# A change to a kernel

A Trainium2 kernel in raw Bass. Each change is traced through the code before it is run; then its result is given, and at the end why.

## The inputs

The reference program's inputs, by name, type and shape:

~~~text
x: float32 [3125, 128]
src: int32 [100000]
dst: int32 [100000]
edge_attr_64: float32 [100000, 64]
L0_gnn_W1a: float32 [128, 256]
L0_gnn_b1a: float32 [256]
L0_gnn_W2a: float32 [256, 256]
L0_gnn_b2a: float32 [256]
L0_gnn_W1b: float32 [256, 256]
L0_gnn_b1b: float32 [256]
L0_gnn_W2b: float32 [256, 128]
L0_gnn_b2b: float32 [128]
L1_gnn_W1: float32 [128, 256]
L1_gnn_att_l1: float32 [4, 64]
L1_gnn_att_r1: float32 [4, 64]
L1_gnn_b1: float32 [256]
L1_gnn_W2: float32 [256, 128]
L1_gnn_att_l2: float32 [4, 32]
L1_gnn_att_r2: float32 [4, 32]
L1_gnn_b2: float32 [128]
L2_gnn_gcn_w: float32 [4, 128, 128]
L2_gnn_gcn_b: float32 [4, 128]
L2_gnn_gru_w_ih: float32 [4, 384, 128]
L2_gnn_gru_w_hh: float32 [4, 384, 128]
L2_gnn_gru_b_ih: float32 [4, 384]
L2_gnn_gru_b_hh: float32 [4, 384]
L3_gnn_W1: float32 [64, 128]
L3_gnn_b1: float32 [128]
L3_gnn_W2: float32 [128, 128]
L3_gnn_b2: float32 [128]
L3_gnn_W3: float32 [128, 128]
L3_gnn_b3: float32 [128]
L3_gnn_W4: float32 [128, 128]
L3_gnn_b4: float32 [128]
~~~

## The kernel

This version passes the check below. Parts that the changes do not touch are left out, as marked.

~~~python
from contextlib import ExitStack
import concourse.bass as bass
from concourse import mybir
P = 128
N_NODES = 3125
NT = -(-N_NODES // P)
NP = NT * P
E = 100000
STEP = 2 * P
NC = -(-E // STEP) * 2
EP = NC * P
PAD_DST = 4095
# ... lines 13 to 23 left out
I32 = mybir.dt.int32
# ... lines 25 to 28 left out
ds = bass.ds
BIG = 1.0e30
ROUND = 8388608.0
def rows(ap, t, n=1):
    return ap[ds(t * P, n * P), :].rearrange("(n p) w -> p n w", p=P)
class Mem:
# ... lines 35 to 40 left out
    def sb(self, name, shape, dt=F32):
        return self.ctx.enter_context(self.nc.sbuf_tensor(name + self.tag, shape, dt))
    def ps(self, name, shape, dt=F32):
        return self.ctx.enter_context(self.nc.psum_tensor(name + self.tag, shape, dt))
    def sem(self, name):
        self.sems.append(self.nc.alloc_semaphore(name + self.tag))
        return self.sems[-1]
# ... lines 48 to 52 left out
def make_constants(nc, K, D):
    with ExitStack() as ctx:
        m = Mem(nc, ctx)
        dst = m.sb("a_dst", [P, NC], I32)
# ... lines 57 to 61 left out
        rowi = m.sb("a_rowi", [1, NT + 1], I32)
        tiles = m.sb("a_tiles", [1, NT + 1])
        pcount = m.ps("a_pcount", [P, NT + 1])
        loaded, ready, counted, summed = (m.sem(f"a_{n}") for n in ("loaded", "ready", "counted", "summed"))
        with nc.Block() as block:
            @block.sync
            def _(sp):
                sp.dma_start(dst[:, :], D["dst_pc"]).then_inc(loaded, 16)
# ... lines 70 to 78 left out
            def _(dve):
# ... lines 80 to 82 left out
                dve.tensor_copy(dstf[:, :], dst[:, :])
                dve.drain()
                for t in range(1, NT + 1):
                    dve.tensor_scalar(junk[:, :], dstf[:, :], float(t * P), 0.0, ALU.is_lt, ALU.add,
# ... lines 87 to 100 left out
                dve.tensor_tensor(row[:, :], row[:, :], tiles[:, :], ALU.add)
# ... lines 102 to 108 left out
def build_counts(nc, K, D):
    BK = -(-NP // BANK)
    with ExitStack() as ctx:
        m = Mem(nc, ctx)
        dst = m.sb("b_dst", [P, NC], I32)
        src = m.sb("b_src", [P, NC], I32)
        dstf = m.sb("b_dstf", [P, NC + 4 * NT])
        srcf = m.sb("b_srcf", [P, NC + 4 * NT])
# ... lines 117 to 123 left out
        loaded, ready, picked, used, closed, moved, diag, stored = (
            m.sem(f"b_{n}") for n in ("loaded", "ready", "picked", "used", "closed", "moved", "diag", "stored"))
        width = [min(BANK, NP - j * BANK) for j in range(BK)]
        def bounds(eng, t):
            lo = eng.value_load(K["bounds"][0:1, ds(t, 1)], min_val=0, max_val=NC // 2 + NT)
            hi = eng.value_load(K["bounds"][0:1, ds(t + 1, 1)], min_val=1, max_val=NC // 2 + NT)
            return lo, hi
        with nc.Block() as block:
            @block.sync
            def _(sp):
                sp.dma_start(dst[:, :], D["dst_pc"]).then_inc(loaded, 16)
                sp.dma_start(src[:, :], D["src_pc"]).then_inc(loaded, 16)
                with sp.Fori(0, NT) as t:
                    sp.wait_ge(diag, t + 1)
                    sp.dma_start(D["counts"][ds(t * P, P), :], arow[:, :]).then_inc(stored, 16)
# ... lines 139 to 144 left out
            def _(dve):
# ... lines 146 to 150 left out
                dve.tensor_copy(dstf[:, 2 * NT:2 * NT + NC], dst[:, :])
                dve.tensor_copy(srcf[:, 2 * NT:2 * NT + NC], src[:, :])
                dve.drain().then_inc(ready, 1)
                with dve.Fori(0, NT) as t:
                    lo, hi = bounds(dve, t)
                    with dve.Fori(lo, hi) as n:
                        for b in range(2):
                            c = dve.snap((n - t + NT) * 2 + b)
                            dve.wait_ge(used, n * 2 + b + 1)
                            dve.tensor_scalar(pick_dst[:, b, :], lane[:, ds(t * P, P)],
                                              dstf[:, ds(c, 1)], None, ALU.is_equal)
                            dve.tensor_scalar(pick_src[:, b, :], lane[:, :],
                                              srcf[:, ds(c, 1)], None, ALU.is_equal).then_inc(picked, 1)
                    dve.wait_ge(moved, (t + 1) * BK + 1)
                    block_ = arow[:, ds(t * P, P)]
                    dve.tensor_tensor(block_, block_, K["identb"][:, :], ALU.add).then_inc(diag, 1)
            @block.scalar
            def _(act):
                act.sem_inc(moved, 1)
                act.sem_inc(stored, 16)
                with act.Fori(0, NT) as t:
# ... lines 172 to 177 left out
            def _(pe):
                pe.wait_ge(ready, 2)
                with pe.Fori(0, NT) as t:
# ... lines 181 to 185 left out
                    with pe.Fori(lo, hi) as n:
# ... lines 187 to 197 left out
def load_counts(nc, K, D, AT, outdeg=None):
    RB = 5
    with ExitStack() as ctx:
# ... lines 201 to 206 left out
        loaded = [m.sem(f"c_loaded{u}") for u in range(GT)]
        ready, turned_in, act_out, dve_out, free = (m.sem(f"c_{n}") for n in ("ready", "turned", "act_out", "dve_out", "free"))
        with nc.Block() as block:
            @block.sync
            def _(sp):
                with sp.Fori(0, NG) as g:
                    for u in range(GT):
                        sp.wait_ge(free, g * GT + u + 1)
                        sp.dma_start(arows[:, u, :], D["counts"][ds((g * GT + u) * P, P), :]).then_inc(loaded[u], 16)
            @block.tensor
            def _(pe):
# ... lines 218 to 220 left out
                with pe.Fori(0, NG) as g:
# ... lines 222 to 241 left out
            def move(eng, copy, first, out, per):
                with eng.Fori(0, NG) as g:
                    for u in range(GT):
                        for r in range(first, 5, 2):
                            eng.wait_ge(turned_in, (g * GT + u) * 5 + r + 1)
                            copy(AT[:, r * RB:(r + 1) * RB, ds((g * GT + u) * P, P)], turned[r][:, :, :]).then_inc(out, 1)
# ... lines 248 to 252 left out
            def _(dve):
# ... lines 254 to 259 left out
                if outdeg is not None:
                    dve.wait_ge(ready, 2)
                    dve.tensor_scalar(outdeg[:, :], pdeg[:, :], -1.0, None, ALU.add)
                    dve.drain()
def split_rows(nc, source, width, parts, scale=None):
    with ExitStack() as ctx:
# ... lines 266 to 268 left out
        loaded = [m.sem(f"s_loaded{b}") for b in range(NB)]
        hi, rest, mid, rest2, lo = (m.sem(f"s_{n}") for n in ("hi", "rest", "mid", "rest2", "lo"))
        with nc.Block() as block:
            @block.sync
            def _(sp):
                for g in range(NG):
                    if g >= NB:
                        sp.wait_ge(lo, g - NB + 1)
                    sp.dma_start(stage[:, g % NB, :, :], rows(source, g * GT, GT)).then_inc(loaded[g % NB], 16)
# ... lines 278 to 291 left out
            def _(dve):
                for g in range(NG):
                    part = [parts[:, k, g * GT:(g + 1) * GT, :] for k in range(SPLIT)]
                    s = stage[:, g % NB, :, :]
                    if scale is not None:
                        dve.wait_ge(loaded[g % NB], 16 * (g // NB + 1))
                        dve.tensor_tensor(s, s, scale[:, g * GT:(g + 1) * GT].unsqueeze(2).broadcast_to([P, GT, width]),
                                          ALU.mult).then_inc(rest, 1)
# ... lines 300 to 305 left out
def sum_neighbours(pe, AT, parts, banks, f, g, half):
    for j in range(NT):
        for k in range(SPLIT):
            mm = pe.matmul(banks, parts[:, k, j, f * P:(f + 1) * P], AT[:, j, ds(g * GW + half * HW, HW)],
                           start=(j == 0 and k == 0), stop=(j == NT - 1 and k == SPLIT - 1))
    return mm
def norm_stats(dve, y, stats, mv, n):
# ... lines 313 to 318 left out
    dve.tensor_scalar(mv[:, 0:n, 1], mv[:, 0:n, 1], 1e-5, None, ALU.add)
    return dve.drain()
def norm_apply(dve, y, mv, n):
    dve.reciprocal(mv[:, 0:n, 1], mv[:, 0:n, 1])
    dve.drain()
    for u in range(n):
        dve.tensor_scalar(y[:, u, :], y[:, u, :], mv[:, u, 0:1], mv[:, u, 1:2], ALU.subtract, ALU.mult)
    return dve.drain()
def gin_conv(nc, K, D, AT, tag, source, fb, w1, b1, w2, b2, ow, target, residual):
    with ExitStack() as ctx:
        m = Mem(nc, ctx)
        parts = m.sb(f"{tag}_parts", [P, SPLIT, NT, fb * P], BF16)
        split_rows(nc, source, fb * P, parts)
# ... lines 332 to 341 left out
        weights, resid, summed, sums_out, hidden, hidden_out, made, taken, var, dev, done, stored = (
            m.sem(f"{tag}_{n}") for n in ("weights", "resid", "summed", "sums_out", "hidden", "hidden_out", "made",
                                          "taken", "var", "dev", "done", "stored"))
        NS = 2 * fb
        with nc.Block() as block:
            @block.sync
            def _(sp):
# ... lines 349 to 353 left out
                with sp.Fori(0, NG) as g:
# ... lines 355 to 358 left out
                    sp.dma_start(rows(target, g * GT, GT), y[:, :, :]).then_inc(stored, 16)
                sp.wait_ge(stored, 16 * NG + 16)
            @block.tensor
            def _(pe):
                pe.wait_ge(weights, 64)
                with pe.Fori(0, NG) as g:
# ... lines 365 to 384 left out
            def _(act):
                act.wait_ge(weights, 64)
                with act.Fori(0, NG) as g:
# ... lines 388 to 396 left out
            def _(dve):
                dve.sem_inc(taken, 1)
                dve.wait_ge(weights, 64)
                with dve.Fori(0, NG) as g:
                    if residual is not None:
                        dve.wait_ge(resid, g * 16 + 16)
                        dve.tensor_tensor(y[:, :, :], y[:, :, :], b2s[:, :].unsqueeze(1).broadcast_to([P, GT, ow]), ALU.add)
# ... lines 404 to 410 left out
                    for u in range(GT):
                        dve.wait_ge(made, g * GT + u + 1)
                        dve.tensor_tensor(y[:, u, :], pa[u % 4][:, 0:ow], b2s[:, :] if residual is None else y[:, u, :],
                                          ALU.add).then_inc(taken, 1)
# ... lines 415 to 421 left out
HEADS = 4
# ... lines 423 to 429 left out
def attention(nc, K, D, source, fin, w, att_l, att_r, bias, ch, target, elu):
# ... lines 431 to 434 left out
    with ExitStack() as ctx:
# ... lines 436 to 441 left out
        with ExitStack() as ctx2:
# ... lines 443 to 453 left out
            weights, loaded, turned, xt_out, free, xwt_made, xwt_out, xw_made, xw_out, al_made, al_out, ones_in, ar_made = (
                m2.sem(f"t_{n}") for n in ("weights", "loaded", "turned", "xt_out", "free", "xwt_made", "xwt_out",
                                           "xw_made", "xw_out", "al_made", "al_out", "ones_in", "ar_made"))
            NTURN = FB * 2
            with nc.Block() as block:
                @block.sync
                def _(sp):
# ... lines 461 to 464 left out
                    with sp.Fori(0, NG) as g:
                        sp.wait_ge(turned, g * GT * FB + 1)
                        sp.dma_start(x[:, :, :], rows(source, g * GT, GT)).then_inc(loaded, 16)
                @block.tensor
                def _(pe):
# ... lines 470 to 472 left out
                    with pe.Fori(0, NG) as g:
# ... lines 474 to 510 left out
                def _(act):
                    act.sem_inc(xwt_out, 2)
                    with act.Fori(0, NG) as g:
                        for hb in range(HB):
                            for half in range(2):
                                i = hb * 2 + half
                                act.wait_ge(xwt_made, g * 2 * HB + i + 1)
                                act.activation(xwt[:, hb, ds(g * GW + half * HW, HW)], pxt[i % 2][:, 0:HW],
# ... lines 519 to 524 left out
                def _(dve):
# ... lines 526 to 531 left out
                    with dve.Fori(0, NG) as g:
# ... lines 533 to 539 left out
                        for u in range(GT):
                            dve.wait_ge(xw_made, g * GT + u + 2)
                            dve.tensor_copy(xw[:, ds(g * GT + u, 1), :, 0:ch],
# ... lines 543 to 558 left out
        (loaded, query_in, scored, sigmoid, maxed, exps, weighted, turned, turned_out, applied, taken,
         low, low_exp, done, stored, act_passed, pool_passed, sp_passed) = (
            m.sem(f"t_{n}") for n in ("loaded", "query_in", "scored", "sigmoid", "maxed", "exps",
                                      "weighted", "turned", "turned_out", "applied", "taken", "low", "low_exp", "done",
                                      "stored", "act_passed", "pool_passed", "sp_passed"))
        def stages(eng, rounds, early, score, apply, weigh, finish, settle):
            def panels(t, last):
                for h in range(HEADS):
                    ahead = None if last and h + 3 >= HEADS else (t + (h + 3) // HEADS, (h + 3) % HEADS)
                    rounds((t, h), ahead, None if last else (t + 1, h))
# ... lines 569 to 572 left out
                    if ahead:
                        score(*ahead)
# ... lines 575 to 585 left out
            with eng.Fori(0, NT - 1) as t:
# ... lines 587 to 599 left out
        with nc.Block() as block:
            @block.sync
            def _(sp):
                sp.sem_inc(loaded, 16)
                def load(t):
# ... lines 605 to 609 left out
                    sp.dma_start(counts[:, ds(slot, 1), :],
                                 D["counts"][ds(row, P), :].rearrange("p (o s) -> p o s", o=1)).then_inc(loaded, 16)
                def store(t):
                    sp.wait_ge(done, t + 2)
                    sp.dma_start(target[ds(t * P, P), :], out[:, :]).then_inc(stored, 16)
                load(0)
                with sp.Fori(0, NT - 1) as t:
# ... lines 617 to 621 left out
            def _(pool):
                def weigh(t, h):
# ... lines 624 to 626 left out
                    pool.tensor_tensor(panel[h][:, :], panel[h][:, :],
                                       counts[:, ds(t % 2, 1), :].rearrange("p o s -> p (o s)"), ALU.mult).then_inc(weighted, 1)
# ... lines 629 to 668 left out
            def _(act):
                act.sem_inc(sigmoid, 2)
                act.sem_inc(turned_out, 2)
                def take_query(t, h):
                    hb = h // per
                    act.activation(query[:, h % 2, :].unsqueeze(1), xwt[:, hb:hb + 1, ds(t * P, P)],
# ... lines 675 to 708 left out
            def _(dve):
# ... lines 710 to 716 left out
                def score(t, h):
                    n = t * HEADS + h
                    if h == 0:
                        dve.wait_ge(loaded, t * 16 + 32)
                        dve.tensor_scalar(absent[:, :], counts[:, ds(t % 2, 1), :].rearrange("p o s -> p (o s)"),
                                          0.0, -BIG, ALU.is_equal, ALU.mult)
                    dve.wait_ge(sigmoid, n * ROUNDS + ROUNDS + 2)
                    dve.scalar_tensor_tensor(out=panel[h][:, :], in0=al[:, h, :],
                                             scalar=ar[:, ds(t, 1), h:h + 1].rearrange("p o h -> p (o h)"),
                                             in1=panel[h][:, :], op0=ALU.add, op1=ALU.mult)
                    dve.drain()
                    dve.tensor_tensor_reduce(panel[h][:, :], panel[h][:, :], absent[:, :], 1.0, -FAR, ALU.add, ALU.max,
                                             top[:, h, 0:1])
                    dve.drain()
                    dve.scalar_tensor_tensor(out=panel[h][:, :], in0=panel[h][:, :], scalar=0.2, in1=panel[h][:, :],
                                             op0=ALU.mult, op1=ALU.max)
                    dve.scalar_tensor_tensor(out=top[:, h, 1:2], in0=top[:, h, 0:1], scalar=0.2, in1=top[:, h, 0:1],
                                             op0=ALU.mult, op1=ALU.max)
                    dve.drain()
                    dve.tensor_scalar(top[:, h, 1:2], top[:, h, 1:2], -1.0, None, ALU.mult).then_inc(maxed, 1)
                def apply(t, h):
# ... lines 738 to 741 left out
                    dve.tensor_scalar(inv[:, h:h + 1], po[h % 2][:, ch:ch + 1], 1e-16, None, ALU.add)
# ... lines 743 to 745 left out
                    dve.scalar_tensor_tensor(out=out[:, h * ch:(h + 1) * ch], in0=po[h % 2][:, 0:ch],
                                             scalar=inv[:, h:h + 1], in1=biasb[:, h * ch:(h + 1) * ch],
                                             op0=ALU.mult, op1=ALU.add).then_inc(taken, 1)
# ... lines 749 to 755 left out
                def settle(t):
                    if elu:
                        dve.wait_ge(low_exp, t + 1)
                        dve.scalar_tensor_tensor(out=out[:, :], in0=neg[:, :], scalar=-1.0, in1=out[:, :],
                                                 op0=ALU.add, op1=ALU.add)
# ... lines 761 to 763 left out
def softmax_norm(nc, K, source, residual, target):
    with ExitStack() as ctx:
# ... lines 766 to 773 left out
        loaded, step, act_step, stored = (m.sem(f"u_{n}") for n in ("loaded", "step", "act_step", "stored"))
        wide = [P, NT, P]
        with nc.Block() as block:
            @block.sync
            def _(sp):
                sp.dma_start(v[:, :, :], source.rearrange("(t p) f -> p t f", p=P)).then_inc(loaded, 16)
                sp.dma_start(x[:, :, :], residual.rearrange("(t p) f -> p t f", p=P)).then_inc(loaded, 16)
                sp.wait_ge(step, 4)
                sp.dma_start(target.rearrange("(t p) f -> p t f", p=P), x[:, :, :]).then_inc(stored, 16)
                sp.wait_ge(stored, 16)
            @block.scalar
            def _(act):
                act.wait_ge(step, 1)
                act.activation(e[:, :, :], v[:, :, :], ACT.Exp).then_inc(act_step, 1)
                act.wait_ge(step, 2)
                act.activation(total[:, :], total[:, :], ACT.Ln).then_inc(act_step, 1)
                act.wait_ge(step, 3)
                act.activation(mv[:, :, 1], mv[:, :, 1], ACT.Sqrt).then_inc(act_step, 1)
            @block.vector
            def _(dve):
# ... lines 794 to 797 left out
                dve.drain().then_inc(step, 1)
                dve.tensor_tensor(x[:, :, :], x[:, :, :], v[:, :, :], ALU.add)
                dve.wait_ge(act_step, 1)
                dve.tensor_reduce(total[:, :], e[:, :, :], AX_X, ALU.add)
                dve.drain().then_inc(step, 1)
# ... lines 803 to 805 left out
                norm_stats(dve, x, stats, mv, NT).then_inc(step, 1)
                dve.wait_ge(act_step, 3)
                norm_apply(dve, x, mv, NT).then_inc(step, 1)
GATES = 3
def gru_degrees(nc, K, AT, outdeg, from_scale, to_scale):
    Q = NP // SC
    with ExitStack() as ctx:
# ... lines 813 to 815 left out
        ready, made, moved, clipped, rooted = (m.sem(f"d_{n}") for n in ("ready", "made", "moved", "clipped", "rooted"))
# ... lines 817 to 848 left out
def gru_block(nc, K, D, AT, b, source, from_scale, to_scale, parts, target, residual):
    split_rows(nc, source, P, parts, from_scale)
    with ExitStack() as ctx:
# ... lines 852 to 868 left out
        (weights, biases, sums, sums_out, convs, convs_out, gates, gates_out, mixed, tanned, state, turned, taken,
         resid, var, dev, done, stored) = (
            m.sem(f"r_{n}") for n in ("weights", "biases", "sums", "sums_out", "convs", "convs_out", "gates",
# ... lines 872 to 874 left out
        with nc.Block() as block:
            @block.sync
            def _(sp):
# ... lines 878 to 883 left out
                with sp.Fori(0, NG) as g:
# ... lines 885 to 888 left out
                    sp.dma_start(rows(target, g * GT, GT), y[:, :, :]).then_inc(stored, 16)
                sp.wait_ge(stored, 16 * NG + 16)
            @block.tensor
            def _(pe):
                pe.sem_inc(turned, 1)
                pe.wait_ge(weights, 80)
                with pe.Fori(0, NG) as g:
# ... lines 896 to 911 left out
            def _(act):
                act.wait_ge(biases, 1)
                with act.Fori(0, NG) as g:
                    for i in range(2):
                        act.wait_ge(convs, g * 2 + i + 1)
                        act.activation(conv[:, halves[i]], pg[2][i][:, 0:HW], ACT.Identity, bias=bg[:, 0:1]).then_inc(convs_out, 1)
                    for i in range(2):
                        act.wait_ge(gates, g * 6 + i + 1)
                        act.activation(reset[:, halves[i]], pg[0][i][:, 0:HW], ACT.Sigmoid, bias=brz[:, 0:1]).then_inc(gates_out, 1)
                    for i in range(2):
                        act.wait_ge(gates, g * 6 + 3 + i)
                        act.activation(keep[:, halves[i]], pg[1][i][:, 0:HW], ACT.Sigmoid, bias=brz[:, 1:2], scale=-1.0).then_inc(gates_out, 1)
                    act.wait_ge(mixed, g * 2 + 2)
                    act.activation(cand[:, :], cand[:, :], ACT.Tanh, bias=bi[:, 2:3]).then_inc(tanned, 1)
                    if residual is not None:
                        act.wait_ge(var, g + 1)
                        act.activation(mv[:, :, 1], mv[:, :, 1], ACT.Sqrt).then_inc(dev, 1)
            @block.vector
            def _(dve):
                dve.sem_inc(taken, 1)
                dve.wait_ge(weights, 80)
                dve.tensor_tensor(brz[:, :], bi[:, 0:2], bh[:, 0:2], ALU.add)
                dve.drain()
                dve.tensor_scalar(brz[:, 1:2], brz[:, 1:2], -1.0, None, ALU.mult)
                dve.drain().then_inc(biases, 1)
                with dve.Fori(0, NG) as g:
                    for i in range(2):
                        dve.wait_ge(sums, g * 2 + i + 1)
                        dve.tensor_tensor(summed[:, halves[i]], pa[i][:, 0:HW], to_scale[:, ds(g * GW + i * HW, HW)],
                                          ALU.mult).then_inc(sums_out, 1)
                    dve.drain()
                    dve.wait_ge(turned, g * GT + 1)
                    for i in range(2):
                        dve.wait_ge(gates_out, g * 4 + i + 1)
                        dve.wait_ge(gates, g * 6 + 5 + i)
                        dve.scalar_tensor_tensor(out=cand[:, halves[i]], in0=reset[:, halves[i]], scalar=bh[:, 2:3],
                                                 in1=pg[2][i][:, 0:HW], op0=ALU.mult, op1=ALU.add).then_inc(mixed, 1)
                    dve.wait_ge(gates_out, g * 4 + 4)
                    dve.wait_ge(tanned, g + 1)
                    dve.scalar_tensor_tensor(out=cand[:, :], in0=cand[:, :], scalar=0.0, in1=keep[:, :],
                                             op0=ALU.max, op1=ALU.mult).then_inc(state, 1)
                    if residual is None:
                        dve.wait_ge(stored, g * 16 + 16)
                    else:
                        dve.wait_ge(resid, g * 16 + 16)
                    for u in range(GT):
                        if u in (0, 4):
                            dve.wait_ge(turned, g * GT + min(u + 4, GT) + 1)
                        result = pa[u // 4][:, u % 4 * P:(u % 4 + 1) * P]
                        if residual is None:
                            dve.tensor_copy(y[:, u, :], result).then_inc(taken, 1)
                        else:
                            dve.tensor_tensor(y[:, u, :], result, y[:, u, :], ALU.add).then_inc(taken, 1)
                    if residual is not None:
                        dve.drain()
                        norm_stats(dve, y, stats, mv, GT).then_inc(var, 1)
                        dve.wait_ge(dev, g + 1)
                        norm_apply(dve, y, mv, GT)
                    dve.drain()
                    dve.sem_inc(done, 1)
RBF = 64
SUB = 4
STEPS = -(-NC // SUB)
NCS = STEPS * SUB
def edge_messages(nc, K, D, source):
    with ExitStack() as ctx:
        m = Mem(nc, ctx)
        W = SUB * P
        src = m.sb("e_src", [P, NCS], I32)
        dst = m.sb("e_dst", [P, NCS], I32)
        dump = m.sb("e_dump", [P, 1])
        before = m.sb("e_before", [P, P])
        zeros = m.sb("e_zeros", [P, NT + 1, P])
        w1 = m.sb("e_w1", [RBF, P])
        w2 = m.sb("e_w2", [P, P])
        b1 = m.sb("e_b1", [P, 1])
        b2 = m.sb("e_b2", [P, P])
        rbf = m.sb("e_rbf", [P, SUB, RBF])
        rbft = m.sb("e_rbft", [RBF, W])
        hid = m.sb("e_hid", [P, W])
        gate = m.sb("e_gate", [P, W])
        src_row = m.sb("e_src_row", [P, 2, W], I32)
# ... lines 994 to 1004 stand in the diff
        tables, ready, zeroed, passed, sp_passed, pe_passed = (
            m.sem(f"e_{n}") for n in ("tables", "ready", "zeroed", "passed", "sp_passed", "pe_passed"))
        (edges, turned, turned_out, hids, gated, hid_out, filt, filt_out, nears, sames, targets, msgs, merges,
         merges_out) = (
            m.sem(f"e_{n}") for n in ("edges", "turned", "turned_out", "hids", "gated", "hid_out", "filt", "filt_out", "nears",
# ... lines 1010 to 1015 stand in the diff
                sp.sem_inc(edges, 16)
                sp.dma_start(src[:, :], D["src_pc2"]).then_inc(tables, 16)
                sp.dma_start(dst[:, :], D["dst_pc2"]).then_inc(tables, 16)
                sp.dma_start(w1[:, :], D["e_W1"]).then_inc(tables, 16)
                sp.dma_start(w2[:, :], D["e_W2"]).then_inc(tables, 16)
                sp.dma_start(b1[:, :], D["e_b1"]).then_inc(tables, 16)
                sp.dma_start(b2[:, :], D["e_b2"].partition_broadcast(P)).then_inc(tables, 16)
                with sp.Fori(0, STEPS) as i:
                    slot, row = sp.snap(i % 2), sp.snap(i * W)
                    sp.wait_ge(edges, i * 32 + 16)
                    sp.sem_inc(sp_passed, 1)
                    sp.wait_ge(turned, i + 1)
                    sp.wait_ge(sames, i + 1)
                    sp.sem_inc(sp_passed, 1)
                    sp.dma_start(rbf[:, :, :],
                                 D["edge_attr"][ds(row, W), :].rearrange("(u p) r -> p u r", p=P)).then_inc(edges, 16)
                    sp.dma_start(src_row[:, ds(slot, 1), :].rearrange("p o e -> p (o e)"),
                                 D["src_row"][0:1, ds(row, W)].broadcast_to([P, W])).then_inc(edges, 16)
            @block.gpsimd
            def _(pool):
                pool.iota(dump[:, :], pattern=[[0, 1]], base=NP, channel_multiplier=1,
                          allow_small_or_imprecise_dtypes=True).then_inc(ready, 1)
                pool.memset(before[:, :], 1.0).then_inc(ready, 1)
                pool.wait_ge(ready, 2)
                pool.affine_select(out=before[:, :], in_=before[:, :], compare_op=ALU.is_gt, fill=0.0, base=0,
                                   pattern=[[-1, P]], channel_multiplier=1).then_inc(ready, 1)
# ... lines 1042 to 1067 stand in the diff
            def _(pe):
                pe.sem_inc(turned, 1)
                pe.sem_inc(hids, 1)
                pe.sem_inc(filt, 1)
                pe.sem_inc(merges, 1)
                pe.wait_ge(tables, 96)
                with pe.Fori(0, STEPS) as i:
                    pe.wait_ge(edges, i * 32 + 48)
                    pe.wait_ge(turned_out, i + 1)
                    pe.sem_inc(pe_passed, 1)
                    for u in range(SUB):
                        mm = pe.transpose(pt[0:RBF, u * P:(u + 1) * P],
                                          rbf[:, u, :], K["identf"][:, :])
                    mm.then_inc(turned, 1)
                    pe.wait_ge(turned_out, i + 2)
                    pe.wait_ge(hid_out, i + 1)
                    pe.matmul(ph[:, :], w1[:, :], rbft[:, :], start=True, stop=True).then_inc(hids, 1)
                    pe.wait_ge(hid_out, i + 2)
                    pe.wait_ge(filt_out, i + 1)
                    for u in range(SUB):
                        mm = pe.matmul(pw[:, u * P:(u + 1) * P], hid[:, u * P:(u + 1) * P], w2[:, :], start=True, stop=True)
                    mm.then_inc(filt, 1)
# ... lines 1090 to 1096 stand in the diff
            def _(act):
                act.sem_inc(turned_out, 1)
                act.sem_inc(hid_out, 1)
                act.sem_inc(merges_out, 1)
                act.wait_ge(tables, 96)
                with act.Fori(0, STEPS) as i:
                    act.wait_ge(hids, i + 1)
                    act.wait_ge(turned, i + 2)
                    act.activation(rbft[:, :], pt[0:RBF, :], ACT.Copy).then_inc(turned_out, 1)
                    act.wait_ge(filt, i + 1)
                    act.wait_ge(hids, i + 2)
                    act.activation(hid[:, :], ph[:, :], ACT.Silu, bias=b1[:, 0:1]).then_inc(hid_out, 1)
                    for u in range(SUB):
                        act.wait_ge(merges, (i + 1) * SUB + 1)
                        act.wait_ge(scattered[u], i * 16 + 16)
                        act.activation(merged[:, u, :], pm[:, u * P:(u + 1) * P], ACT.Copy).then_inc(merges_out, 1)
            @block.vector
            def _(dve):
# ... lines 1115 to 1129 stand in the diff
                    dve.wait_ge(edges, i * 32 + 48)
                    dve.wait_ge(merges, i * SUB + 1)
                    for u in range(SUB):
                        dve.tensor_scalar(same[:, u * P:(u + 1) * P],
                                          src_row[:, ds(i % 2, 1), u * P:(u + 1) * P].rearrange("p o e -> p (o e)"),
                                          srcf[:, u:u + 1], None, ALU.is_equal)
                    dve.drain().then_inc(sames, 1)
                    for u in range(SUB):
                        dve.tensor_tensor_reduce(junk[:, :], same[:, u * P:(u + 1) * P], before[:, :], 1.0, 0.0,
                                                 ALU.mult, ALU.add, earlier[:, u:u + 1])
                        dve.drain()
# ... lines 1141 to 1163 stand in the diff
        w3 = m.sb("n_w3", [P, P])
        w4 = m.sb("n_w4", [P, P])
        b3 = m.sb("n_b3", [P, 1])
        b4 = m.sb("n_b4", [P, P])
        part = m.sb("n_part", [P, SUB, GT, P])
        x = m.sb("n_x", [P, GT, P])
        aggt = m.sb("n_aggt", [P, GW])
        hid = m.sb("n_hid", [P, GW])
        stats = m.sb("n_stats", [P, GT, 6])
        mv = m.sb("n_mv", [P, GT, 2])
        pt = [m.ps(f"n_pt{i}", [P, BANK]) for i in range(2)]
        ph = [m.ps(f"n_ph{i}", [P, BANK]) for i in range(2)]
        po = [m.ps(f"n_po{i}", [P, BANK]) for i in range(2)]
        weights, loaded, x_loaded, added, turned, turned_out, hids, hid_out, outs, var, dev, done, stored, sp_passed = (
            m.sem(f"n_{n}") for n in ("weights", "loaded", "x_loaded", "added", "turned", "turned_out", "hids", "hid_out", "outs",
                                      "var", "dev", "done", "stored", "sp_passed"))
        with nc.Block() as block:
            @block.sync
            def _(sp):
                sp.sem_inc(stored, 16)
                sp.dma_start(w3[:, :], D["e_W3"]).then_inc(weights, 16)
                sp.dma_start(w4[:, :], D["e_W4"]).then_inc(weights, 16)
                sp.dma_start(b3[:, :], D["e_b3"]).then_inc(weights, 16)
                sp.dma_start(b4[:, :], D["e_b4"].partition_broadcast(P)).then_inc(weights, 16)
                with sp.Fori(0, NG) as g:
                    sp.wait_ge(stored, g * 16 + 16)
                    for u in range(SUB):
                        sp.dma_start(part[:, u, :, :], rows(D["acc"][u], g * GT, GT)).then_inc(loaded, 16)
                    sp.dma_start(x[:, :, :], rows(source, g * GT, GT)).then_inc(x_loaded, 16)
                    sp.wait_ge(x_loaded, g * 16 + 16)
                    sp.sem_inc(sp_passed, 1)
                    sp.wait_ge(done, g + 1)
                    sp.dma_start(rows(target, g * GT, GT), x[:, :, :]).then_inc(stored, 16)
                sp.wait_ge(stored, 16 * NG + 16)
            @block.tensor
            def _(pe):
                pe.wait_ge(weights, 64)
                with pe.Fori(0, NG) as g:
                    pe.wait_ge(added, g + 1)
                    for u in range(GT):
                        mm = pe.transpose(pt[u // 4][:, u % 4 * P:(u % 4 + 1) * P], part[:, 0, u, :], K["identf"][:, :])
                    mm.then_inc(turned, 1)
                    pe.wait_ge(turned_out, g + 1)
                    for i in range(2):
                        pe.matmul(ph[i][:, 0:HW], w3[:, :], aggt[:, i * HW:(i + 1) * HW], start=True, stop=True).then_inc(hids, 1)
                    pe.wait_ge(hid_out, g * 2 + 2)
                    for u in range(GT):
                        mm = pe.matmul(po[u // 4][:, u % 4 * P:(u % 4 + 1) * P], hid[:, u * P:(u + 1) * P], w4[:, :],
                                       start=True, stop=True)
                    mm.then_inc(outs, 1)
            @block.scalar
            def _(act):
                act.wait_ge(weights, 64)
                with act.Fori(0, NG) as g:
                    for i in range(2):
                        act.wait_ge(hids, g * 2 + i + 1)
                        act.activation(hid[:, i * HW:(i + 1) * HW], ph[i][:, 0:HW], ACT.Silu, bias=b3[:, 0:1]).then_inc(hid_out, 1)
                    act.wait_ge(var, g + 1)
                    act.activation(mv[:, :, 1], mv[:, :, 1], ACT.Sqrt).then_inc(dev, 1)
            @block.vector
            def _(dve):
                dve.wait_ge(weights, 64)
                with dve.Fori(0, NG) as g:
                    dve.wait_ge(loaded, (g + 1) * SUB * 16)
                    for u in range(1, SUB):
                        dve.tensor_tensor(part[:, 0, :, :], part[:, 0, :, :], part[:, u, :, :], ALU.add)
                        dve.drain()
                    dve.sem_inc(added, 1)
                    dve.wait_ge(x_loaded, g * 16 + 16)
                    dve.tensor_scalar(x[:, :, :], x[:, :, :], 2.0, None, ALU.mult)
                    dve.drain()
                    dve.tensor_tensor(x[:, :, :], x[:, :, :], b4[:, :].unsqueeze(1).broadcast_to([P, GT, P]), ALU.add)
                    dve.wait_ge(turned, g + 1)
                    dve.tensor_copy(aggt[:, 0:4 * P], pt[0][:, :])
                    dve.tensor_copy(aggt[:, 4 * P:GW], pt[1][:, 0:P])
                    dve.drain().then_inc(turned_out, 1)
                    dve.wait_ge(outs, g + 1)
                    for u in range(GT):
                        dve.tensor_tensor(x[:, u, :], x[:, u, :], po[u // 4][:, u % 4 * P:(u % 4 + 1) * P], ALU.add)
                    dve.drain()
# ... lines 1244 to 1247 left out
def gnn_program(nc, D):
# ... lines 1249 to 1260 left out
    with ExitStack() as ctx:
        m = Mem(nc, ctx)
        K = dict(identf=m.sb("identf", [P, P]), identb=m.sb("identb", [P, P], BF16),
                 bounds=m.sb("bounds", [1, NT + 1], I32), first_edge=m.sb("first_edge", [1, NT + 1]))
# ... lines 1265 to 1293 left out
def laid_out(inputs):
# ... lines 1295 to 1315 left out
    src, dst = edges(a["src"], NP - 1, NCS), edges(a["dst"], PAD_DST, NCS)
    out = {
        "x": padded(a["x"], NP),
        "dst_pc": by_chunk(dst[:EP]), "src_pc": by_chunk(src[:EP]),
        "dst_pc2": by_chunk(dst), "src_pc2": by_chunk(src), "src_row": src.reshape(1, -1),
# ... lines 1321 to 1354 left out
~~~

## The check

Each version is built for the chip and then run in the instruction-level simulator with its race detector on. The run must end, and the outputs must be finite and agree with the reference within bounds. A version can fail by a data race, a semaphore race, a deadlock, NaN or inf, wrong values, a read of memory that it has not written, or a refusal by the build. The simulator fills memory that was never written with NaN and refuses most reads of bytes that still belong to an earlier tile. The race detector takes semaphore waits and drains, with what follows from them, as order. Queue order serves between TensorE's matmuls and transposes, except in the row-tile case below; on another engine it does not order a compute instruction's write after an earlier compute instruction's read, whatever the distance. It also counts as data races, when nothing orders them, two engines on one PSUM bank and 32-partition quadrant, reads included; two matmuls from different row tiles of one tiling mode into one bank and quadrant; and two Pool instructions in which different Q7 cores both read or both write the same 16 partitions, the cores being counted from each operand's start partition. A wait on an engine's compute instruction covers its earlier compute instructions. Most reads of SBUF or PSUM bytes last written under another tensor's name are refused, padding included.

## Change 1, to the kernel above

~~~diff
--- before.py
+++ after.py
@@ -994,11 +994,11 @@
         srcf = m.sb("e_srcf", [P, SUB])
         gap = m.sb("e_gap", [P, SUB])
         earlier = m.sb("e_earlier", [P, SUB])
-        target = m.sb("e_target", [P, SUB], I32)
-        near = m.sb("e_near", [P, SUB], I32)
+        target = m.sb("e_target", [P, 2, SUB], I32)
+        near = m.sb("e_near", [P, 2, SUB], I32)
         same = m.sb("e_same", [P, W])
         junk = m.sb("e_junk", [P, P])
-        nodes = m.sb("e_nodes", [P, SUB, P])
+        nodes = m.sb("e_nodes", [P, 2, SUB, P])
         msg = m.sb("e_msg", [P, SUB, P])
         merged = m.sb("e_merged", [P, SUB, P])
         pt, ph, pw, pm = (m.ps(f"e_p{n}", [P, BANK]) for n in "thwm")
@@ -1010,6 +1010,12 @@
                                       "sames", "targets", "msgs", "merges", "merges_out"))
         gathered = [m.sem(f"e_gathered{u}") for u in range(SUB)]
         scattered = [m.sem(f"e_scattered{u}") for u in range(SUB)]
+        def in_pairs(eng, step):
+            with eng.Fori(0, (STEPS - 1) // 2) as j:
+                for s in range(2):
+                    step(j * 2 + s, s)
+            if (STEPS - 1) % 2:
+                step(STEPS - 2, 0)
         with nc.Block() as block:
             @block.sync
             def _(sp):
@@ -1042,26 +1048,27 @@
                 pool.wait_ge(zeroed, 1)
                 for u in range(SUB):
                     pool.dma_start(D["acc"][u].rearrange("(t p) f -> p t f", p=P), zeros[:, :, :]).then_inc(scattered[u], 16)
-                def gather(i):
+                def gather(i, s):
                     pool.wait_ge(nears, i + 1)
                     for u in range(SUB):
                         pool.wait_ge(msgs, i * SUB + u + 1)
                         pool.sem_inc(passed, 1)
-                        pool.indirect_dma_start(out=nodes[:, u, :], out_offset=None, in_=source,
-                                                in_offset=bass.IndirectOffsetOnAxis(ap=near[:, u:u + 1], axis=0)).then_inc(gathered[u], 16)
-                def scatter(i):
+                        pool.indirect_dma_start(out=nodes[:, s, u, :], out_offset=None, in_=source,
+                                                in_offset=bass.IndirectOffsetOnAxis(ap=near[:, s, u:u + 1], axis=0)).then_inc(gathered[u], 16)
+                def scatter(i, s):
                     pool.wait_ge(targets, i + 1)
                     for u in range(SUB):
                         pool.wait_ge(merges_out, i * SUB + u + 2)
                         pool.wait_ge(scattered[u], i * 16 + 16)
                         pool.sem_inc(passed, 1)
                         pool.indirect_dma_start(out=D["acc"][u], in_=merged[:, u, :], in_offset=None, compute_op=ALU.add,
-                                                out_offset=bass.IndirectOffsetOnAxis(ap=target[:, u:u + 1], axis=0)).then_inc(scattered[u], 16)
-                gather(0)
-                with pool.Fori(0, STEPS - 1) as i:
-                    gather(i + 1)
-                    scatter(i)
-                scatter(STEPS - 1)
+                                                out_offset=bass.IndirectOffsetOnAxis(ap=target[:, s, u:u + 1], axis=0)).then_inc(scattered[u], 16)
+                def ahead(i, s):
+                    gather(i + 1, 1 - s)
+                    scatter(i, s)
+                gather(0, 0)
+                in_pairs(pool, ahead)
+                scatter(STEPS - 1, (STEPS - 1) % 2)
                 for u in range(SUB):
                     pool.wait_ge(scattered[u], 16 * STEPS + 16)
             @block.tensor
@@ -1090,7 +1097,7 @@
                     pe.wait_ge(sames, i + 2)
                     pe.wait_ge(merges_out, i * SUB + 1)
                     for u in range(SUB):
-                        pe.wait_ge(msgs, (i + 1) * SUB + u + 1)
+                        pe.wait_ge(msgs, (i + 2) * SUB + u + 1)
                         pe.matmul(pm[:, u * P:(u + 1) * P], same[:, u * P:(u + 1) * P], msg[:, u, :],
                                   start=True, stop=True).then_inc(merges, 1)
             @block.scalar
@@ -1115,15 +1122,15 @@
                 dve.sem_inc(sames, 1)
                 dve.sem_inc(filt_out, 1)
                 dve.memset(zeros[:, :, :], 0.0).then_inc(zeroed, 1)
-                dve.sem_inc(msgs, SUB)
+                dve.sem_inc(msgs, 2 * SUB)
                 dve.wait_ge(tables, 96)
                 dve.tensor_scalar(dst[:, :], dst[:, :], float(NP - 1), None, ALU.min)
                 dve.drain()
-                def near_of(i):
-                    dve.tensor_copy(near[:, :], dst[:, ds(i * SUB, SUB)]).then_inc(nears, 1)
-                near_of(0)
+                def near_of(i, s):
+                    dve.tensor_copy(near[:, s, :], dst[:, ds(i * SUB, SUB)]).then_inc(nears, 1)
+                near_of(0, 0)
                 dve.wait_ge(ready, 3)
-                def step(i):
+                def step(i, s):
                     dve.tensor_copy(srcf[:, :], src[:, ds(i * SUB, SUB)])
                     dve.drain()
                     dve.tensor_scalar(gap[:, :], srcf[:, :], dump[:, 0:1], -1.0, ALU.subtract, ALU.mult)
@@ -1141,23 +1148,20 @@
                     dve.scalar_tensor_tensor(out=gap[:, :], in0=earlier[:, :], scalar=0.0, in1=gap[:, :],
                                              op0=ALU.is_gt, op1=ALU.mult)
                     dve.drain()
-                    for u in range(SUB):
-                        dve.wait_ge(scattered[u], i * 16 + 16)
-                    dve.tensor_tensor(target[:, :], gap[:, :], srcf[:, :], ALU.add).then_inc(targets, 1)
+                    dve.wait_ge(merges_out, i * SUB + 1)
+                    dve.tensor_tensor(target[:, s, :], gap[:, :], srcf[:, :], ALU.add).then_inc(targets, 1)
                     dve.wait_ge(filt, i + 2)
                     dve.tensor_tensor(msg[:, :, :], pw[:, :].rearrange("p (u f) -> p u f", u=SUB),
                                       b2[:, :].unsqueeze(1).broadcast_to([P, SUB, P]), ALU.add).then_inc(filt_out, 1)
                     dve.drain()
                     for u in range(SUB):
                         dve.wait_ge(gathered[u], i * 16 + 16)
-                        dve.tensor_tensor(msg[:, u, :], msg[:, u, :], nodes[:, u, :], ALU.mult).then_inc(msgs, 1)
-                with dve.Fori(0, STEPS - 1) as i:
-                    dve.wait_ge(gathered[SUB - 1], i * 16 + 16)
-                    for u in range(SUB - 1):
-                        dve.wait_ge(gathered[u], i * 16 + 16)
-                    near_of(i + 1)
-                    step(i)
-                step(STEPS - 1)
+                        dve.tensor_tensor(msg[:, u, :], msg[:, u, :], nodes[:, s, u, :], ALU.mult).then_inc(msgs, 1)
+                def prepared(i, s):
+                    near_of(i + 1, 1 - s)
+                    step(i, s)
+                in_pairs(dve, prepared)
+                step(STEPS - 1, (STEPS - 1) % 2)
 def node_update(nc, K, D, source, target):
     with ExitStack() as ctx:
         m = Mem(nc, ctx)
~~~

### Trace

1. Hunks in order.
 - Hunk 1: `target`, `near` and `nodes` gain a slot dimension of 2.
 - Hunk 2: `in_pairs(eng, step)` unrolls the chunk loop by two and passes slot `s`.
 - Hunk 3 (Pool): `gather(i, s)` and `scatter(i, s)` use slotted buffers. The semaphores remain `gathered[u]` and `scattered[u]`.
 - Hunk 4 (PE): the wait on `msgs` goes from `(i + 1) * SUB + u + 1` to `(i + 2) * SUB + u + 1`.
 - Hunk 5 (DVE): the seed of `msgs` becomes `2 * SUB`; `near_of` and `step` take a slot.
 - Hunk 6 (DVE): the four waits on `scattered` before the write of `target` become one on `merges_out`; the waits on `gathered` before `near_of(i + 1)` are removed.

2. Loop arithmetic. NC = 391 * 2 = 782 and SUB = 4, so STEPS = 196. `(STEPS - 1) // 2` = 97 pairs cover i = 0..193. 195 is odd, so `step(STEPS - 2, 0)` runs i = 194 in slot 0, and the tail runs i = 195 with slot 195 % 2 = 1. Each i thus gets slot i % 2, and the next chunk gets `1 - s`. Pool and DVE use the same helper, so their slots agree.

3. Shapes and space. `near[:, s, u:u+1]` and `target[:, s, u:u+1]` are still [P, 1] offsets, and `nodes[:, s, u, :]` is still [P, P]. `target[:, s, :]` is [P, SUB], matching `gap`. Growth per partition is 2048 bytes for `nodes` plus 16 + 16. The total cannot be formed from the printed lines. Dim 0 stays the partition dimension, so the operands are of the same kind as before.

4. `msgs` counts. With seed 8, the value after DVE finishes part u of step k is 8 + 4k + u + 1. PE at step i waits for 4(i + 2) + u + 1, which is exactly part u of step i. For i = 0, u = 0 that is 9, the first real product; for i = 195, u = 3 it is 792 = 8 + 784, the last. `gather(i)` waits for 4i + u + 1, which is part u of step i-2. `gather(0)` and `gather(1)` pass on the seed (at most 4 and 8).

5. Does `gather(i)` overwrite a slot of `nodes` still being read? Slot i % 2 was last read by the multiply of step i-2, and the wait of step 4 names precisely that multiply. Part u has its own columns. Covered.

6. Does `near_of(i + 1, 1 - s)` overwrite offsets that `gather(i - 1)` is still reading? DVE's step i-1 executed `dve.wait_ge(gathered[u], i * 16 + 16)` with index i-1, thus a count of 16i, for every u. If that count really means that gathers 0..i-1 are complete, the slot is free. The answer rests on the meaning of the count, taken up in step 9.

7. Does the new wait protect `target`? Slot i % 2 was last used by `scatter(i - 2)`. `dve.wait_ge(merges_out, i * SUB + 1)` has seed 1, so it needs all four ScalarE copies of step i-1. Each of these followed `act.wait_ge(scattered[u], i * 16 + 16)` with index i-1, i.e. 16i. The zeroing DMA gives 16 and each scatter 16, so 16i covers scatters 0..i-2. For i = 2 the count 32 is the zeroing plus scatter 0. The removed waits are replaced transitively.
 Two scatters on one `scattered[u]` cannot overlap, since Pool waits for `scattered[u]` at `i * 16 + 16` before issuing scatter i.

8. Deadlock? DVE step i needs `gather(i)`. Pool issues that after `scatter(i - 2)` and before `scatter(i - 1)`. `gather(i)` needs `nears` = i + 1, given at the start of `prepared(i - 1)`, and products of step i-2. `scatter(i - 2)` needs target and merges of step i-2. None of these requires step i, so there is no cycle. At the tail, `scatter(195)` needs only step 195.

9. Can two gathers on the same `gathered[u]` now be in flight together? Before the change, `near_of(i + 1)` came only after DVE had waited for every `gathered[u]` at `i * 16 + 16`, and `gather(i + 1)` waits on `nears` at i + 2. That held each gather back until its predecessor had landed. Those waits are gone, so the first trip goes as follows.
 - DVE: `near_of(0, 0)` makes `nears` 1. `prepared(0, 0)` runs `near_of(1, 1)` first, making it 2, with no wait on `gathered` anywhere before.
 - Pool: `gather(0, 0)` issues four DMAs, each +16 on `gathered[u]`. `ahead(0, 0)` calls `gather(1, 1)`: `nears` >= 2 is met and `msgs` >= 4 + u + 1 (at most 8) is met by the seed.
 - So a second DMA is issued on `gathered[0]` while the first may be unfinished; nothing on Pool waits for `gathered`.
 - DVE step 0 then runs `dve.wait_ge(gathered[0], 0 * 16 + 16)`.

10. Could queue order on Pool still make that wait sound? The Trainium skill, on DMA, states that a completion is up to sixteen separate +1 increments from engines that finish independently, that two DMAs through the same engine are not ordered by it, and that two in flight sharing one semaphore can satisfy a threshold before the first has landed. Increments from chunks 0 and 1 can therefore jointly bring `gathered[0]` to 16 while slot 0 is partly unwritten. `passed` is incremented beside each DMA and adds no wait.

11. A middle trip, i = 100. `gather(101, u)` needs `nears` >= 102, given at the start of `prepared(100)`, and `msgs` >= 404 + u + 1, the product of step 99. Step 99 confirmed only gather 99. `gather(100)` may still be pending when `gather(101)` starts on the same semaphore, and DVE's wait for 1616 can be met by either. At the last trip `gather(195)` has no successor, but it may overlap `gather(194)`, whose wait for 3120 has the same ambiguity. The two slots separate the data, not the counts.

12. Remaining place: `msg` is rewritten at step i after `dve.wait_ge(merges, i * SUB + 1)`, which with seed 1 covers the PE reads of step i-1. Unaffected by the new seed.

13. Weighing. Slots, thresholds, `target` reuse and the tail hold. The fault is the shared `gathered[u]` with two unordered gathers outstanding. It is present from chunk 0 on, since no line orders gather 1's increments after DVE's wait for gather 0. A stale or unordered read of `nodes` would be a consequence of that wait. The forecast is a semaphore race on `gathered[u]`.

Verdict before the run: it fails with a semaphore race (chance of passing: 5 in 100).

### Result

The version failed with a semaphore race.

~~~text
SemaphoreRace: DVE (I-11842) waits for semaphore $120 e_gathered0_26 >= 16, which can be met by Pool (I-11428) (incremented it to 16) and also by Pool (I-11464) (incremented it to 32): on hardware the wait may pass after either.
~~~

## Trying a fix

Step 9 found it: the DVE wait for `e_gathered0_26` >= 16 belongs to gather 0, while Pool's two named increments, to 16 and 32, are gathers 0 and 1. A repair can give each slot its own semaphores and count chunks per slot; restoring the removed waits would undo the overlap.

~~~diff
--- before.py
+++ after.py
@@ -1009,5 +1009,5 @@
             m.sem(f"e_{n}") for n in ("edges", "turned", "turned_out", "hids", "gated", "hid_out", "filt", "filt_out", "nears",
                                       "sames", "targets", "msgs", "merges", "merges_out"))
-        gathered = [m.sem(f"e_gathered{u}") for u in range(SUB)]
+        gathered = [[m.sem(f"e_gathered{s}_{u}") for u in range(SUB)] for s in range(2)]
         scattered = [m.sem(f"e_scattered{u}") for u in range(SUB)]
         def in_pairs(eng, step):
@@ -1055,5 +1055,5 @@
                         pool.sem_inc(passed, 1)
                         pool.indirect_dma_start(out=nodes[:, s, u, :], out_offset=None, in_=source,
-                                                in_offset=bass.IndirectOffsetOnAxis(ap=near[:, s, u:u + 1], axis=0)).then_inc(gathered[u], 16)
+                                                in_offset=bass.IndirectOffsetOnAxis(ap=near[:, s, u:u + 1], axis=0)).then_inc(gathered[s][u], 16)
                 def scatter(i, s):
                     pool.wait_ge(targets, i + 1)
@@ -1156,5 +1156,5 @@
                     dve.drain()
                     for u in range(SUB):
-                        dve.wait_ge(gathered[u], i * 16 + 16)
+                        dve.wait_ge(gathered[s][u], i * 8 + (16 - 8 * s))
                         dve.tensor_tensor(msg[:, u, :], msg[:, u, :], nodes[:, s, u, :], ALU.mult).then_inc(msgs, 1)
                 def prepared(i, s):
~~~

The wait becomes 16 times the gathers issued into slot s: 16 for chunks 0 and 1, 1568 for 194 and 195. The next increment on that semaphore, from gather i + 2, follows `msgs` for the product of step i, which comes after the wait. That also keeps `near` and `nodes` ordered. Four more semaphores are needed, and the semaphore total rests on left-out lines; a second hidden fault is possible, but the traced `target` chain holds. Chance of passing: 88 in 100.

The patched version passed the check.

The pass confirms that the separate `gathered[s][u]` semaphores and the per-slot count remove the race; it covers no chip run, and it does not test the three edits singly. The patch cures the fault. It takes back no line of the change and adds no wait, so gathers into the two slots may still overlap, at the cost of four semaphores. The printed code shows no other place to mend.

## Why change 1 failed

The deciding rule is on the Trainium skill's DMA page: engines post +1 independently, so two DMAs in flight on one semaphore can fill a count early. Before the change, the waits on `gathered` ahead of `near_of(i + 1)` held the next gather back through `nears`, so its increments were ordered after them. A chip could read stale `nodes` rows.

The trace in hindsight. Step 9 decided it, and step 10 gave the reason that queue order does not rescue the wait. Recounted, 792, 405 to 408 for `gather(101)`, 1616, 3120 and 98 gathers per slot agree.

The message settles the doubt that step 6 left open: with two gathers on one semaphore, the count does not prove the named gather complete. The protection of `near` therefore rested on the faulty count, and the per-slot wait restores it in the patched version. The pass also supports the `target`, `msgs` and tail steps as far as the checker sees. No second fault was named.

To carry over. Where two DMAs can be in flight on one completion semaphore, as after the removal of a wait between them, look at each wait that counts only the earlier one. The later DMA's increments must be ordered after that wait or after the increments that it counts. If they are ordered after neither, put such an order back, or give each slot its own semaphore and its own count, which leaves the DMAs free to overlap.
